# A change to a kernel

A Trainium2 kernel in Tile for eight cores. Each change is traced through the code before it is run; then its result is given, and at the end why.

## The inputs

From the reference program:

~~~python
kernel_name = 'mk_recurrent_d1_jaxref_r4_507147'
~~~

The reference program's inputs, by name, type and shape, before any split over the cores:

~~~text
L0_attn_x: bfloat16 [8, 1024, 256]
L0_attn_input_weights: bfloat16 [256, 256]
L0_attn_xis: bfloat16 [256]
L0_attn_proj_matrix: bfloat16 [256, 256]
L0_ffn_w1_w: bfloat16 [1024, 256]
L0_ffn_w1_s: bfloat16 [1024]
L0_ffn_w2_w: bfloat16 [1024, 256]
L0_ffn_w2_s: bfloat16 [1024]
L0_ffn_h1_w: bfloat16 [1024, 1024]
L0_ffn_h1_s: bfloat16 [1024]
L0_ffn_h2_w: bfloat16 [1024, 1024]
L0_ffn_h2_s: bfloat16 [1024]
L0_ffn_w3_w: bfloat16 [256, 1024]
L0_ffn_w3_s: bfloat16 [256]
~~~

## The kernel

This version passes the check below.

~~~python
import math
import concourse.bass as bass
from concourse import mybir
from concourse.libnrt import logical_to_physical_core_id
from concourse.masks import make_identity
from concourse.replica_groups import get_dma_mask_from_physical
BF = mybir.dt.bfloat16
F32 = mybir.dt.float32
ACT = mybir.ActivationFunctionType
ALU = mybir.AluOpType
ET = mybir.EngineType
CORES = ("core_a", "core_b", "hbm")
CHUNKS = [[0, 1], [2, 3], [4], [5], [6], [7]]
XI = [[0, 1, 2, 3], [4, 6, 5, 7]]
A11, A12, NA22, S1, S2, S3, S4 = range(7)
def input_shard_spec():
    return {
        "L0_attn_x": (CORES, None, None),
        "L0_ffn_h1_w": (("core_a", "core_b"), "hbm"),
        "L0_ffn_h2_w": (("core_a", "core_b"), "hbm"),
        "L0_ffn_h2_s": (("core_a", "core_b"),),
        "L0_ffn_w3_w": (None, CORES),
        "L0_attn_input_weights": (CORES, None),
    }
def kernel(tc, ins, outs):
    nc = tc.nc
    x, out = ins["L0_attn_x"], outs[0]
    w1, w2 = ins["L0_ffn_w1_w"], ins["L0_ffn_w2_w"]
    h1w, h2w, w3 = ins["L0_ffn_h1_w"], ins["L0_ffn_h2_w"], ins["L0_ffn_w3_w"]
    xis = ins["L0_attn_xis"]
    V, G, S, PE = nc.vector, nc.gpsimd, nc.scalar, nc.tensor
    with (
        tc.sbuf_pool(name="const", bufs=1) as cp,
        tc.sbuf_pool(name="work", bufs=2) as wp,
        tc.psum_pool(name="ps", bufs=8) as pp,
    ):
        def ps_f32():
            return pp.tile([128, 512], F32, name="ps", tag="ps")
        def ps_bf():
            return pp.tile([128, 1024], BF, name="psb", tag="ps")
        def flat(ap):
            return ap.rearrange("p a b -> p (a b)")
        ident = cp.tile([128, 128], BF, name="ident")
        x_sb = cp.tile([128, 8, 256], BF, name="x_sb")
        w12_sb = cp.tile([128, 16, 256], BF, name="w12_sb", tag="hB0")
        w1_sb, w2_sb = w12_sb[:, 0:8, :], w12_sb[:, 8:16, :]
        pj_sb = cp.tile([128, 2, 256], BF, name="pj_sb")
        iw_sb = cp.tile([32, 256], BF, name="iw_sb")
        h1_sb = cp.tile([128, 2, 512], BF, name="h1_sb")
        h2_sb = cp.tile([128, 2, 512], BF, name="h2_sb")
        w3_sb = cp.tile([128, 2, 128], BF, name="w3_sb")
        sca_sb = cp.tile([16, 128], BF, name="sca_sb")
        scb_sb = cp.tile([14, 128], BF, name="scb_sb")
        xis_bc = cp.tile([128, 256], BF, name="xis_bc")
        xv = x[0].rearrange("(p i) d -> p i d", i=8)
        w1v = w1.rearrange("(t p) d -> p t d", p=128)
        w2v = w2.rearrange("(t p) d -> p t d", p=128)
        nc.sync.dma_start(out=x_sb[:, 0:2, :], in_=xv[:, 0:2, :])
        S.dma_start(out=x_sb[:, 2:4, :], in_=xv[:, 2:4, :])
        nc.sync.dma_start(out=w1_sb[:, 0:4, :], in_=w1v[:, 0:4, :])
        nc.sync.dma_start(out=x_sb[:, 4:8, :], in_=xv[:, 4:8, :])
        S.dma_start(out=w2_sb[:, 0:4, :], in_=w2v[:, 0:4, :])
        nc.sync.dma_start(out=sca_sb[0:8, :], in_=ins["L0_ffn_w1_s"].rearrange("(t p) -> t p", p=128))
        nc.sync.dma_start(out=sca_sb[8:16, :], in_=ins["L0_ffn_w2_s"].rearrange("(t p) -> t p", p=128))
        nc.sync.dma_start(out=w1_sb[:, 4:8, :], in_=w1v[:, 4:8, :])
        nc.sync.dma_start(out=w2_sb[:, 4:8, :], in_=w2v[:, 4:8, :])
        nc.sync.dma_start(out=h1_sb[:], in_=h1w.rearrange("(h q) k -> q h k", h=2))
        nc.sync.dma_start(out=pj_sb[:], in_=ins["L0_attn_proj_matrix"].rearrange("(t p) d -> p t d", p=128))
        nc.sync.dma_start(out=h2_sb[:], in_=h2w.rearrange("(h q) k -> q h k", h=2))
        pid = nc.sync.partition_id()
        pid_act = S.partition_id()
        zero = cp.tile([128, 512], BF, name="zero")
        V.memset(zero[:], 0.0)
        make_identity(nc, ident[:])
        dummy = cp.tile([128, 1], F32, name="dummy")
        eps = cp.tile([128, 1], F32, name="eps")
        V.memset(eps[:], 1e-5)
        S.activation(dummy[:], zero[:, 0:1], ACT.Sqrt)
        w12T = cp.tile([128, 4, 1024], BF, name="w12T", tag="hB1")
        w1T, w2T = w12T[:, 0:2, :], w12T[:, 2:4, :]
        pjT = cp.tile([128, 2, 256], BF, name="pjT")
        iwT = cp.tile([128, 2, 32], BF, name="iwT")
        mine = [cp.tile([128, 1792 + 320 * l], BF, name=f"mine{l}") for l in range(2)]
        ev = [cp.tile([128, 8, 1792 + 320 * l], BF, name=f"ev{l}") for l in range(2)]
        recv = [cp.tile([128, 7, 256 * len(c)], BF, name=f"recv{n}") for n, c in enumerate(CHUNKS)]
        sca = cp.tile([128, 16], F32, name="sca")
        scb = cp.tile([128, 14], F32, name="scb")
        bias2 = cp.tile([128, 2], F32, name="bias2")
        nhab = cp.tile([128, 256], BF, name="nhab")
        xn = cp.tile([128, 8, 256], BF, name="xn", tag="xn")
        y_sb = [cp.tile([128, 256 * len(c)], BF, name=f"y{n}") for n, c in enumerate(CHUNKS)]
        xnT = [cp.tile([128, 2, 512], BF, name=f"xnT{g}") for g in range(2)]
        xsq = [cp.tile([128, 512], BF, name=f"xsq{g}") for g in range(2)]
        feat = [cp.tile([128, 2, 512], BF, name=f"feat{g}") for g in range(2)]
        s_sb = [cp.tile([128, 4, 256], BF, name=f"s{g}") for g in range(2)]
        hA = [cp.tile([128, 8, 512], BF, name=f"hA{g}", tag=f"hA{g}") for g in range(2)]
        def tr(ps_ap, in_ap):
            n = in_ap.shape[0]
            PE.transpose(ps_ap, in_ap, ident[:n, :n])
        mvs, rss = [], []
        sts = {}
        def ln_bn(t):
            sts[t] = wp.tile([128, 6], F32, name=f"st{t}", bufs=1)
            V.bn_stats(sts[t][:], x_sb[:, t, :])
        def ln_rstd(g):
            mv = cp.tile([128, 4, 2], F32, name=f"mv{g}")
            for i in range(4):
                V.bn_aggr(mv[:, i, :], sts[4 * g + i][:])
            rs = cp.tile([128, 4], F32, name=f"rs{g}")
            S.activation(rs[:], mv[:, :, 1], ACT.Sqrt, bias=eps[:])
            mvs.append(mv)
            rss.append(rs)
        def ln_recip(g):
            V.reciprocal(rss[g][:], rss[g][:])
        def ln_norm(g, i, eng):
            mv, rs = mvs[g], rss[g]
            o, xi = xn[:, 4 * g + i, :], x_sb[:, 4 * g + i, :]
            eng.tensor_scalar(o, xi, mv[:, i, 0:1], rs[:, i : i + 1], ALU.subtract, ALU.mult)
        def xn_transpose(g, eng):
            ps = ps_bf()
            for i in range(4):
                for kt in range(2):
                    tr(ps[:, kt * 512 + i * 128 : kt * 512 + (i + 1) * 128],
                       xn[:, XI[g][i], kt * 128 : (kt + 1) * 128])
            if eng is S:
                S.copy(flat(xnT[g][:]), ps[:])
            else:
                V.tensor_copy(flat(xnT[g][:]), ps[:])
        def w_transpose(src, dst, half, eng):
            ps = ps_bf()
            for kt in range(2):
                for i in range(4):
                    tr(ps[:, kt * 512 + i * 128 : kt * 512 + (i + 1) * 128],
                       src[:, 4 * half + i, kt * 128 : (kt + 1) * 128])
            o = dst[:, :, half * 512 : (half + 1) * 512]
            iv = ps[:].rearrange("p (a b) -> p a b", a=2)
            if eng is S:
                S.copy(o, iv)
            else:
                V.tensor_copy(o, iv)
        raws = {}
        def h_transpose(l, src):
            ps = ps_bf()
            for k in range(4):
                for h in range(2):
                    o = (2 * k + h) * 128
                    tr(ps[:, o : o + 128], src[:, h, k * 128 : (k + 1) * 128])
            raws[l] = cp.tile([128, 1024], BF, name=f"raw{l}", tag="raw")
            V.tensor_copy(raws[l][:], ps[:])
        def h_pieces(l, eng):
            m = mine[l][:, 0:1792].rearrange("p (a b) -> p a b", a=7)
            def blkv(b):
                return m[:, b, :].rearrange("p (k c) -> p k c", k=2)
            rv = raws[l][:].rearrange("p (j c h r) -> p h c j r", j=2, c=2, h=2)
            a11, a12, a21, a22 = rv[:, 0, 0], rv[:, 0, 1], rv[:, 1, 0], rv[:, 1, 1]
            eng.tensor_copy(blkv(A11), a11)
            eng.tensor_copy(blkv(A12), a12)
            eng.tensor_tensor(blkv(S1), a21, a22, ALU.add)
            eng.tensor_tensor(blkv(S3), a11, a21, ALU.subtract)
            eng.tensor_tensor(blkv(S2), blkv(S1), a11, ALU.subtract)
            eng.tensor_scalar(blkv(NA22), a22, -1.0, None, ALU.mult)
            eng.tensor_tensor(blkv(S4), a12, blkv(S2), ALU.subtract)
        def stage1_mm(g, i):
            pa, pb = ps_f32(), ps_f32()
            for kt in range(2):
                PE.matmul(pa[:], w1T[:, kt, i * 128 : (i + 1) * 128], xnT[g][:, kt, :],
                          start=kt == 0, stop=kt == 1)
            for kt in range(2):
                PE.matmul(pb[:], w2T[:, kt, i * 128 : (i + 1) * 128], xnT[g][:, kt, :],
                          start=kt == 0, stop=kt == 1)
            return pa, pb
        def stage1_post(g, i, pab):
            pa, pb = pab
            sil = wp.tile([128, 512], F32, name="sil", bufs=2)
            S.activation(sil[:], pa[:], ACT.Silu, scale=sca[:, i : i + 1])
            V.scalar_tensor_tensor(hA[g][:, i, :], pb[:], sca[:, 8 + i : 9 + i], sil[:], ALU.mult, ALU.mult)
        def stage1_tile(g, i):
            stage1_post(g, i, stage1_mm(g, i))
        Ts = {}
        def t_tiles(key):
            Ts[key] = [wp.tile([128, 4, 256], BF, name=f"T{n}") for n in range(4)]
        def t_ops(key, src, k0):
            t1, t2, t3, t4 = (t[:, k0 : k0 + 2, :] for t in Ts[key])
            sv = src[:].rearrange("p (k h) n -> p h k n", h=2)[:, :, k0 : k0 + 2, :]
            b11, b12, b21, b22 = sv[:, 0, :, 0:256], sv[:, 0, :, 256:512], sv[:, 1, :, 0:256], sv[:, 1, :, 256:512]
            V.tensor_tensor(t1, b12, b11, ALU.subtract)
            V.tensor_tensor(t2, b22, t1, ALU.subtract)
            V.tensor_tensor(t3, b22, b12, ALU.subtract)
            V.tensor_tensor(t4, t2, b21, ALU.subtract)
        def unit(l, g, src, dst, key, ts, c0, w):
            n = len(ts)
            T1, T2, T3, T4 = (t[:, :, c0 : c0 + w] for t in Ts[key])
            sv = src[:].rearrange("p (k h) n -> p h k n", h=2)
            B11, B21 = sv[:, 0, :, c0 : c0 + w], sv[:, 1, :, c0 : c0 + w]
            B22 = sv[:, 1, :, 256 + c0 : 256 + c0 + w]
            P, Q, R, W = ps_f32(), ps_f32(), ps_f32(), ps_f32()
            e = ev[l][:, :, 0:1792].rearrange("p r (b k c) -> p r b k c", b=7, k=2)
            def mm(bank, blk, rhs, first):
                for ti, t in enumerate(ts):
                    for kt in range(4):
                        PE.matmul(bank[:, ti * w : (ti + 1) * w], e[:, 2 * t + kt // 2, blk, kt % 2, :],
                                  rhs[:, kt, :], start=first and ti == 0 and kt == 0, stop=True,
                                  skip_group_check=True)
            def act(half, c, ap, tis=None):
                if l:
                    a, b = (0, n) if tis is None else (tis[0], tis[-1] + 1)
                    o = dst[:].rearrange("p (k h) n -> p h k n", h=2)[:, half, ts[a] : ts[b - 1] + 1, c + c0 : c + c0 + w]
                    S.activation(o, ap[:, a * w : b * w].rearrange("p (k n) -> p k n", k=b - a), ACT.Gelu)
                    return
                for ti, t in enumerate(ts):
                    if tis is None or ti in tis:
                        j = 2 * t + half
                        S.activation(dst[:, j, c + c0 : c + c0 + w], ap[:, ti * w : (ti + 1) * w], ACT.Gelu,
                                     scale=scb[:, j : j + 1])
            m1 = wp.tile([128, 512], F32, name="m1", bufs=1)
            u2 = wp.tile([128, 512], F32, name="u2")
            u3 = wp.tile([128, 512], F32, name="u3", bufs=1)
            c22 = wp.tile([128, 512], F32, name="c22", bufs=1)
            mm(P, A11, B11, True)
            V.tensor_copy(m1[:], P[:])
            mm(Q, S2, T2, True)
            V.tensor_tensor(u2[:], Q[:], m1[:], ALU.add)
            mm(P, A12, B21, False)
            act(0, 0, P)
            yield
            mm(Q, S3, T3, False)
            V.tensor_tensor(u3[:], Q[:], m1[:], ALU.add)
            yield
            mm(R, S1, T1, True)
            V.tensor_tensor(c22[:], R[:], u3[:], ALU.add)
            act(1, 256, c22)
            yield
            mm(W, NA22, T4, True)
            V.tensor_tensor(u3[:], W[:], u3[:], ALU.add)
            act(1, 0, u3)
            yield
            mm(R, S4, B22, False)
            for hh in range(2):
                V.tensor_tensor(u2[:, hh * 256 : (hh + 1) * 256], R[:, hh * 256 : (hh + 1) * 256],
                                u2[:, hh * 256 : (hh + 1) * 256], ALU.add)
                act(0, 256, u2, range(hh * n // 2, (hh + 1) * n // 2))
        def run(*a, mid=()):
            for n, _ in enumerate(unit(*a)):
                if n < len(mid):
                    mid[n]()
        def feats_mm(g):
            sq1 = wp.tile([128, 512], BF, name="sq1")
            G.tensor_tensor(xsq[g][:], xnT[g][:, 0, :], xnT[g][:, 0, :], ALU.mult)
            G.tensor_tensor(sq1[:], xnT[g][:, 1, :], xnT[g][:, 1, :], ALU.mult)
            G.tensor_tensor(xsq[g][:], xsq[g][:], sq1[:], ALU.add)
        def feats(g):
            for r in range(2):
                ps = ps_f32()
                for kt in range(2):
                    PE.matmul(ps[:], pjT[:, kt, r * 128 : (r + 1) * 128], xnT[g][:, kt, :],
                              start=kt == 0, stop=False)
                PE.matmul(ps[:], nhab[:, r * 128 : (r + 1) * 128], xsq[g][:], start=False, stop=True)
                S.activation(feat[g][:, r, :], ps[:], ACT.Exp, scale=scb[:, 10 + r : 11 + r])
        def attn(g):
            for t2 in range(2):
                ps = ps_f32()
                for t in range(2):
                    for r in range(2):
                        PE.matmul(ps[:, t * 256 : (t + 1) * 256],
                                  feat[g][:, r, (2 * t2 + t) * 128 : (2 * t2 + t + 1) * 128],
                                  ev[1][:, :, 2048 + 32 * r : 2080 + 32 * r], start=r == 0, stop=r == 1)
                V.tensor_copy(flat(s_sb[g][:, 2 * t2 : 2 * t2 + 2, :]), ps[:])
        EVEN, ODD = (0, 2, 4, 6), (1, 3, 5, 7)
        def last_mm(t, hsrc, ks, ps=None, d0=0, d1=256):
            first = ps is None
            if first:
                ps = ps_f32()
            for n, kt in enumerate(ks):
                PE.matmul(ps[:, d0:d1], hsrc[:, kt, t * 128 : (t + 1) * 128],
                          ev[1][:, kt, 1792 + d0 : 1792 + d1],
                          start=first and n == 0, stop=not first and n == len(ks) - 1, skip_group_check=True)
            return ps
        def last_a(g, t, ps, d0=0, d1=256):
            n = d1 - d0
            th = wp.tile([128, n], F32, name=f"th{n}")
            qq = wp.tile([128, n], F32, name=f"qq{n}")
            S.activation(th[:], ps[:, d0:d1], ACT.Tanh, scale=0.5)
            V.tensor_tensor(qq[:], ps[:, d0:d1], s_sb[g][:, t, d0:d1], ALU.mult)
            return th, qq, d0, d1
        def last_b(g, t, tq):
            th, qq, d0, d1 = tq
            sg = wp.tile([128, d1 - d0], BF, name=f"sg{d1 - d0}")
            V.scalar_tensor_tensor(sg[:], th[:], 1.0, qq[:], ALU.add, ALU.mult)
            return sg, d0, d1
        def last_c(g, t, sgd):
            sg, d0, d1 = sgd
            tt = XI[g][t]
            n = next(n for n, c in enumerate(CHUNKS) if tt in c)
            o = CHUNKS[n].index(tt) * 256
            V.tensor_tensor(y_sb[n][:, o + d0 : o + d1], sg[:], x_sb[:, tt, d0:d1], ALU.add)
        def last2_a(g, tiles, hsrc):
            pss = [last_mm(t, hsrc, ODD, last_mm(t, hsrc, EVEN)) for t in tiles]
            return [last_a(g, t, ps) for t, ps in zip(tiles, pss)]
        def last2_b(g, tiles, tqs):
            sgs = [last_b(g, t, tq) for t, tq in zip(tiles, tqs)]
            for t, sg in zip(tiles, sgs):
                last_c(g, t, sg)
        with tc.collective(
            replica_groups=[list(range(8))],
            shared_outs=[e[:] for e in ev] + [r[:] for r in recv],
            sems=2 + len(CHUNKS),
        ) as cc:
            def gather(l):
                cc.remote_dma_broadcast_einops(
                    ev[l][:], mine[l][:], remote_sem=cc.sems[l],
                    repeat="R p f -> S p R f",
                )
            def gather_wait(l):
                cc.wait_inc(cc.sems[l], 16, acquire=[ev[l][:]])
            def send(cs):
                for arm in tc.SwitchCoreId([ET.Pool]):
                    r = arm.logical % 8
                    dst = logical_to_physical_core_id(arm.logical - r, arm.node_id_4)
                    inc = 0
                    for q in range(1, 8):
                        src = logical_to_physical_core_id(arm.logical - r + q, arm.node_id_4)
                        inc += get_dma_mask_from_physical(src, dst).bit_count()
                    for c in cs:
                        if r:
                            cc.remote_dma(
                                recv[c][:, r - 1, :], y_sb[c][:], remote_sem=cc.sems[2 + c],
                                pid=dst % 8, routing_id=arm.pa.rid,
                                dma_engine_mask=get_dma_mask_from_physical(int(arm) % 128, dst),
                            )
                        else:
                            cc.wait_inc(cc.sems[2 + c], inc, acquire=[recv[c][:]])
            def store(c):
                n = len(CHUNKS[c])
                t0 = CHUNKS[c][0]
                ov = out.rearrange("r (p i) d -> p r i d", i=8)[:, :, t0 : t0 + n, :]
                S.dma_start(out=ov[:, 0], in_=y_sb[c][:].rearrange("p (i d) -> p i d", i=n), cond=pid_act == 0)
                nc.sync.dma_start(out=ov[:, 1:8],
                                  in_=recv[c][:].rearrange("p r (i d) -> p r i d", i=n),
                                  cond=pid == 0)
            with tc.manual_schedule(engines={ET.PE, ET.Activation, ET.DVE, ET.Pool}):
                ps = ps_f32()
                for i in range(7):
                    PE.matmul(ps[:], zero[:, 0:128], zero[:], start=True, stop=True)
                for t in range(4):
                    ln_bn(t)
                ln_rstd(0)
                ln_recip(0)
                G.dma_start(out=scb_sb[0:8, :], in_=ins["L0_ffn_h1_s"].rearrange("(t p) -> t p", p=128))
                G.dma_start(out=scb_sb[8:10, :], in_=ins["L0_ffn_h2_s"].rearrange("(t p) -> t p", p=128))
                G.dma_start(out=scb_sb[10:12, :], in_=xis.rearrange("(t p) -> t p", p=128))
                G.dma_start(out=scb_sb[12:14, :], in_=ins["L0_ffn_w3_s"].rearrange("(t p) -> t p", p=128))
                G.dma_start(out=iw_sb[:], in_=ins["L0_attn_input_weights"][:, :])
                G.dma_start(out=w3_sb[:], in_=w3.rearrange("(t p) k -> p t k", p=128))
                G.dma_start(out=xis_bc[:], in_=xis.rearrange("(o d) -> o d", o=1).to_broadcast([128, 256]))
                for i in range(4):
                    ln_norm(0, i, V)
                w_transpose(w1_sb, w1T, 0, S)
                w_transpose(w2_sb, w2T, 0, S)
                pst = ps_bf()
                tr(pst[:, :16], sca_sb[:])
                xn_transpose(0, V)
                w_transpose(w1_sb, w1T, 1, S)
                for t in range(4, 8):
                    ln_bn(t)
                ln_rstd(1)
                ln_recip(1)
                V.tensor_copy(sca[:], pst[:, :16])
                m0 = stage1_mm(0, 0)
                w_transpose(w2_sb, w2T, 1, V)
                m1 = stage1_mm(0, 1)
                h_transpose(0, h1_sb)
                m2 = stage1_mm(0, 2)
                for i, m in enumerate((m0, m1, m2)):
                    stage1_post(0, i, m)
                for i in range(4):
                    ln_norm(1, i, G)
                h_pieces(0, G)
                gather(0)
                stage1_tile(0, 3)
                stage1_tile(0, 4)
                pst = ps_bf()
                tr(pst[:, :14], scb_sb[:])
                V.tensor_copy(scb[:], pst[:, :14])
                V.tensor_scalar(bias2[:], scb[:, 10:12], 2.0, -math.log(512.0), ALU.mult, ALU.add)
                for t in range(2):
                    V.tensor_scalar(h2_sb[:, t, :], h2_sb[:, t, :], scb[:, 8 + t : 9 + t], None, ALU.mult)
                for t in range(2):
                    V.tensor_scalar(w3_sb[:, t, :], w3_sb[:, t, :], scb[:, 12 + t : 13 + t], None, ALU.mult)
                stage1_tile(0, 5)
                xn_transpose(1, S)
                stage1_tile(0, 6)
                stage1_tile(0, 7)
                feats_mm(0)
                feats_mm(1)
                G.tensor_scalar(nhab[:], xis_bc[:], -0.5, None, ALU.mult)
                t_tiles("A0")
                iwsq = cp.tile([128, 2, 32], BF, name="iwsq")
                for i in range(8):
                    stage1_tile(1, i)
                    if i == 0:
                        t_ops("A0", hA[0], 0)
                    if i == 1:
                        t_ops("A0", hA[0], 2)
                    if i == 2:
                        h_transpose(1, h2_sb)
                    if i == 4:
                        ps = ps_bf()
                        for kt in range(2):
                            for n in range(2):
                                o = kt * 256 + n * 128
                                tr(ps[:, o : o + 128], pj_sb[:, n, kt * 128 : (kt + 1) * 128])
                            tr(ps[:, 512 + kt * 32 : 544 + kt * 32], iw_sb[:, kt * 128 : (kt + 1) * 128])
                        V.tensor_copy(flat(pjT[:]), ps[:, 0:512])
                        V.tensor_copy(flat(iwT[:]), ps[:, 512:576])
                        V.tensor_tensor(iwsq[:], iwT[:], iwT[:], ALU.mult)
                        V.tensor_tensor(iwsq[:, 0, :], iwsq[:, 0, :], iwsq[:, 1, :], ALU.add)
                    if i == 5:
                        ps = ps_bf()
                        for t in range(2):
                            tr(ps[:, t * 128 : (t + 1) * 128], w3_sb[:, t, :])
                        V.tensor_copy(mine[1][:, 1792:2048], ps[:, 0:256])
                h_pieces(1, G)
                gather_wait(0)
                hB = [cp.tile([128, 8, 512], BF, name=f"hB{g}", tag=f"hB{g}") for g in range(2)]
                ps = ps_f32()
                for r in range(2):
                    o = ps[:, r * 32 : (r + 1) * 32]
                    for kt in range(2):
                        PE.matmul(o, pjT[:, kt, r * 128 : (r + 1) * 128], iwT[:, kt, :], start=kt == 0, stop=False)
                    PE.matmul(o, nhab[:, r * 128 : (r + 1) * 128], iwsq[:, 0, :], start=False, stop=True)
                for r in range(2):
                    S.activation(mine[1][:, 2048 + 32 * r : 2080 + 32 * r], ps[:, r * 32 : (r + 1) * 32], ACT.Exp,
                                 scale=scb[:, 10 + r : 11 + r], bias=bias2[:, r : r + 1])
                gather(1)
                gather_wait(1)
                feats(0)
                feats(1)
                U0, U1, ALL = (0, 1), (2, 3), (0, 1, 2, 3)
                t_tiles("A1")
                run(0, 0, hA[0], hB[0], "A0", U0, 0, 256, mid=[lambda: t_ops("A1", hA[1], 0)])
                run(0, 0, hA[0], hB[0], "A0", U1, 0, 256, mid=[lambda: t_ops("A1", hA[1], 2)])
                t_tiles("B0")
                run(0, 1, hA[1], hB[1], "A1", U0, 0, 256, mid=[lambda: t_ops("B0", hB[0], 0)])
                run(0, 1, hA[1], hB[1], "A1", U1, 0, 256, mid=[lambda: t_ops("B0", hB[0], 2)])
                hC = [cp.tile([128, 8, 512], BF, name=f"hC{g}", tag=f"hA{g}") for g in range(2)]
                t_tiles("B1")
                run(1, 0, hB[0], hC[0], "B0", U0, 0, 256, mid=[lambda: t_ops("B1", hB[1], 0), lambda: None, lambda: attn(0)])
                run(1, 0, hB[0], hC[0], "B0", U1, 0, 256, mid=[lambda: t_ops("B1", hB[1], 2), lambda: None, lambda: attn(1)])
                ua = unit(1, 1, hB[1], hC[1], "B1", ALL, 0, 128)
                ub = unit(1, 1, hB[1], hC[1], "B1", ALL, 128, 128)
                next(ua)
                t01 = last2_a(0, (0, 1), hC[0])
                next(ua)
                next(ua)
                next(ua)
                last2_b(0, (0, 1), t01)
                t23 = last2_a(0, (2, 3), hC[0])
                next(ua, None)
                next(ub)
                last2_b(0, (2, 3), t23)
                t45 = last2_a(1, (0, 2), hC[1])
                next(ub)
                s4 = last_b(1, 0, t45[0])
                s5 = last_b(1, 2, t45[1])
                next(ub)
                last_c(1, 0, s4)
                last_c(1, 2, s5)
                next(ub)
                next(ub, None)
                q1 = last_a(1, 1, last_mm(1, hC[1], ODD, last_mm(1, hC[1], EVEN)))
                p3 = last_mm(3, hC[1], ODD, None, 0, 128)
                p4 = last_mm(3, hC[1], ODD, None, 128, 256)
                s1 = last_b(1, 1, q1)
                q3 = last_a(1, 3, last_mm(3, hC[1], EVEN, p3, 0, 128), 0, 128)
                last_c(1, 1, s1)
                q4 = last_a(1, 3, last_mm(3, hC[1], EVEN, p4, 128, 256), 128, 256)
                s3 = last_b(1, 3, q3)
                s4 = last_b(1, 3, q4)
                last_c(1, 3, s3)
                last_c(1, 3, s4)
            for cs in ([0], [1], [2, 3], [4, 5]):
                send(cs)
                for c in cs:
                    store(c)
~~~

## The check

Each version is built for the chip and then run in the instruction-level simulator with its race detector on. The run must end, and the outputs must be finite and agree with the reference within bounds. A version can fail by a data race, a semaphore race, a deadlock, NaN or inf, wrong values, a read of memory that it has not written, or a refusal by the build. The simulator fills memory that was never written with NaN and refuses most reads of bytes that still belong to an earlier tile. Tile gives a tile its slot at its first write; tiles of one tag take their slots in the order in which the code first writes them, while other ready work may be reordered; a deadlock over slots is found when the kernel is built.

## Change 1, to the kernel above

~~~diff
--- before.py
+++ after.py
@@ -187,7 +187,7 @@
             V.tensor_tensor(t2, b22, t1, ALU.subtract)
             V.tensor_tensor(t3, b22, b12, ALU.subtract)
             V.tensor_tensor(t4, t2, b21, ALU.subtract)
-        def unit(l, g, src, dst, key, ts, c0, w):
+        def unit(l, g, src, dst, key, ts, c0, w, fin=False):
             n = len(ts)
             T1, T2, T3, T4 = (t[:, :, c0 : c0 + w] for t in Ts[key])
             sv = src[:].rearrange("p (k h) n -> p h k n", h=2)
@@ -226,19 +226,31 @@
             mm(Q, S3, T3, False)
             V.tensor_tensor(u3[:], Q[:], m1[:], ALU.add)
             yield
-            mm(R, S1, T1, True)
-            V.tensor_tensor(c22[:], R[:], u3[:], ALU.add)
-            act(1, 256, c22)
+            def q22():
+                mm(R, S1, T1, True)
+                V.tensor_tensor(c22[:], R[:], u3[:], ALU.add)
+                if not fin:
+                    act(1, 256, c22)
+            def q21():
+                mm(W, NA22, T4, True)
+                c = wp.tile([128, 512], F32, name="m1", bufs=1) if fin else u3
+                V.tensor_tensor(c[:], W[:], u3[:], ALU.add)
+                act(1, 0, c)
+            (q21 if fin else q22)()
             yield
-            mm(W, NA22, T4, True)
-            V.tensor_tensor(u3[:], W[:], u3[:], ALU.add)
-            act(1, 0, u3)
+            (q22 if fin else q21)()
             yield
+            if fin:
+                act(1, 256, c22)
             mm(R, S4, B22, False)
-            for hh in range(2):
-                V.tensor_tensor(u2[:, hh * 256 : (hh + 1) * 256], R[:, hh * 256 : (hh + 1) * 256],
-                                u2[:, hh * 256 : (hh + 1) * 256], ALU.add)
-                act(0, 256, u2, range(hh * n // 2, (hh + 1) * n // 2))
+            m = 4 if fin else 2
+            cw = 512 // m
+            for hh in range(m):
+                V.tensor_tensor(u2[:, hh * cw : (hh + 1) * cw], R[:, hh * cw : (hh + 1) * cw],
+                                u2[:, hh * cw : (hh + 1) * cw], ALU.add)
+                act(0, 256, u2, range(hh * n // m, (hh + 1) * n // m))
+                if fin and hh == 1:
+                    yield
         def run(*a, mid=()):
             for n, _ in enumerate(unit(*a)):
                 if n < len(mid):
@@ -447,7 +459,7 @@
                 run(1, 0, hB[0], hC[0], "B0", U0, 0, 256, mid=[lambda: t_ops("B1", hB[1], 0), lambda: None, lambda: attn(0)])
                 run(1, 0, hB[0], hC[0], "B0", U1, 0, 256, mid=[lambda: t_ops("B1", hB[1], 2), lambda: None, lambda: attn(1)])
                 ua = unit(1, 1, hB[1], hC[1], "B1", ALL, 0, 128)
-                ub = unit(1, 1, hB[1], hC[1], "B1", ALL, 128, 128)
+                ub = unit(1, 1, hB[1], hC[1], "B1", ALL, 128, 128, True)
                 next(ua)
                 t01 = last2_a(0, (0, 1), hC[0])
                 next(ua)
@@ -466,13 +478,15 @@
                 last_c(1, 0, s4)
                 last_c(1, 2, s5)
                 next(ub)
+                p1 = last_mm(1, hC[1], ODD, last_mm(1, hC[1], EVEN))
+                next(ub)
+                q1 = last_a(1, 1, p1)
                 next(ub, None)
-                q1 = last_a(1, 1, last_mm(1, hC[1], ODD, last_mm(1, hC[1], EVEN)))
+                s1 = last_b(1, 1, q1)
                 p3 = last_mm(3, hC[1], ODD, None, 0, 128)
                 p4 = last_mm(3, hC[1], ODD, None, 128, 256)
-                s1 = last_b(1, 1, q1)
+                last_c(1, 1, s1)
                 q3 = last_a(1, 3, last_mm(3, hC[1], EVEN, p3, 0, 128), 0, 128)
-                last_c(1, 1, s1)
                 q4 = last_a(1, 3, last_mm(3, hC[1], EVEN, p4, 128, 256), 128, 256)
                 s3 = last_b(1, 3, q3)
                 s4 = last_b(1, 3, q4)
~~~

### Trace

1. The hunks in order.
 - `unit(..., fin=False)`: a new ninth parameter.
 - Body of `unit`: the fifth and sixth products become closures `q22` (bank R, tile `c22`) and `q21` (bank W, result in `u3`, or for `fin` in a new `wp` tile named "m1", bufs=1). With `fin`, `q21` runs first, and `act(1, 256, c22)` moves behind the fourth yield. The closing loop runs m = 4 or 2 trips of cw = 512 // m columns, with an extra yield after hh == 1 for `fin`.
 - `ub` is built with `True`.
 - Tail: `p1` is issued after the fourth `next(ub)`. A fifth `next(ub)` is added, then `q1`, then `next(ub, None)`. `s1` and `last_c(1, 1, s1)` move around `p3` and `p4`.

2. Units without `fin`. `(q21 if fin else q22)()` runs q22: R, c22 = R + u3, act(1,256). Then q21: W, `c` is `u3`, u3 = W + u3 in place, act(1,0). With m = 2 and cw = 256 the loop ranges are as before. The added yield is guarded by `fin`, so there are still four yields. `run` and the five `next(ua...)` calls see the same sequence. This part is equivalent to the old text.

3. Yields of `ub`.
 - next 1: P, Q, P again, act(0,0).
 - next 2: u3 = Q + m1.
 - next 3: q21.
 - next 4: q22.
 - next 5: act(1,256), R with S4, trips hh = 0 and 1.
 - next 6: trips 2 and 3, then the end.

 The caller has a `next(ub)` after the fifth `next(ua, None)`, one after t45, one after s5, one after `last_c(1, 2, s5)`, one after `p1`, and finally `next(ub, None)`. That is six. The fifth stops on the yield at hh == 1, so no StopIteration escapes.

4. Does swapping q21 and q22 spoil `u3`? The old code overwrote u3 with W + u3 only after c22 had read it. With q21 first, an in-place write would feed c22 a wrong value. For `fin`, `c = wp.tile([128, 512], F32, name="m1", bufs=1)` receives W + u3 and u3 keeps Q + m1. q22 then computes R + u3 from the intact value, so c22 matches the old sum.

5. Does the new "m1" tile wait for ever, or take live bytes? The one slot holds m1 of `ub`. Its accesses are `V.tensor_copy(m1[:], P[:])`, the u2 add in next 1 and the u3 add in next 2. All are on DVE, in code before q21's add in next 3. The old tile's release therefore depends only on earlier instructions, and nothing names m1 afterwards. `c` is written in full, 512 columns, before `act(1, 0, c)` reads it. It has the same shape and dtype, so the slot does not grow. No later unit asks for "m1".

6. Are the operands legal? `V.tensor_tensor(c[:], W[:], u3[:], ALU.add)` has one PSUM input, one SBUF input and an SBUF output. The Trainium skill's PSUM page allows VectorE at most one tensor input from PSUM, so this fits. The 128-column adds of R and u2 have the same form.

7. The loop with m = 4, n = 4, w = 128, cw = 128. Trip 0 adds columns 0:128, with range(0, 1). Trip 1 adds 128:256, with range(1, 2). Trip 3 adds 384:512, with range(3, 4). In `act`, l = 1 gives a, b = hh, hh + 1, so the source is `ap[:, hh*128:(hh+1)*128]` with k = 1. The destination is k index hh alone, [128, 1, 128] on both sides. The four trips cover j = 0, 2, 4, 6 at columns 384:512 once each.

8. Does `p1` read hC[1] too early? It reads token columns 128:256 for all eight j. Even j come from act(0, 0, P) with c0 = 128, in next 1. Odd j come from act(1, 0, c), in next 3. Both precede `p1`, which follows next 4. Moving q21 ahead supplies the odd half, and Tile orders PE behind those ACT writes.

9. `p3` and `p4` read ODD j at columns 384:512. These are written by act(1,256,c22), now in next 5, before `p3`. The EVEN parts in q3 and q4 need all four act(0,256) trips, and next 6 precedes them. c22 is written in next 4 and read in next 5, with no other writer of its single slot in between.

10. PSUM. R opens with start at q22, and p1's matmuls come between R's two products. Could p1's start clear R's bits? R is still held until the last u2 add, so p1 has another of the eight slots, and `first_mm` clears only its own bank. Then `mm(R, S4, B22, False)` adds to S1·T1 after c22's read of R, a WAR that Tile tracks.

 W is now first written before R. Slots go at first write, so this only changes the order. The order is P, Q, two for t45, W, R, p1, p3, p4. P is done after act(0,0), Q after u3, the t45 banks after `last_a`, W after c's add, and p1 after `q1`. At p4 at most p3 and p4 need to be held, R's last read being earlier in the code. Every release lies before the write that may need it, so no cycle forms over eight banks.

11. Small work tiles. `q1` takes th256 and qq256 (bufs=2). The t45 pair was read by s4 and s5 after next 2. sg256 of s4 and s5 was read by the two `last_c` calls before next 4, so s1 finds a free slot. th128, qq128 and sg128 are used twice with two buffers. q1 needs `s_sb[1]` row 1, written by `attn(1)` earlier.

12. Does the manual order on the engines deadlock? Each dependency of a moved instruction (act(1,256) on c22, q1 on p1, s1 on q1, last_c on s1) points backward in the code, so queues following it cannot close a cycle. `last_c(1, 1, s1)` fills the chunk of tile 6 before `send`. Semaphores and gathers are unaltered.

13. Weighing. No step left a fault. The riskiest access is the read of u3 by c22 after q21, closed by the separate `c` tile under `fin`. Next is p1's early read of the odd rows, closed by q21 in next 3. The forecast is that the version will pass.

Verdict before the run: it passes the check (chance of passing: 94 in 100).

### Result

The version passed the check.

## Why change 1 passed

A near version deadlocked:

~~~text
concourse.bass_interp.DeadlockException: Deadlock detected!
Tile u3_1285 (needed by I-1406, InstTensorTensor from kernel.py::238) is waiting for a slot of tag 'u3' (without tag= or offset=, a tile's tag is its name) of pool 'work' (bufs=1); all of that tag's slots are held by u3_1283.
If the tiles on a line above must be live at the same time, raise bufs= for their tag or give some of them another tag.
Core 0, ins I-1407, InstActivation from kernel.py::208 deadlocked waiting for instruction I-1406, InstTensorTensor from kernel.py::238 to complete in instruction I-1407
[cut]
~~~

From that version to this one:

~~~diff
--- before.py
+++ after.py
@@ -217,5 +217,4 @@
             u3 = wp.tile([128, 512], F32, name="u3", bufs=1)
             c22 = wp.tile([128, 512], F32, name="c22", bufs=1)
-            c21 = wp.tile([128, 512], F32, name="u3", bufs=1) if fin else None
             mm(P, A11, B11, True)
             V.tensor_copy(m1[:], P[:])
@@ -235,5 +234,5 @@
             def q21():
                 mm(W, NA22, T4, True)
-                c = c21 if fin else u3
+                c = wp.tile([128, 512], F32, name="m1", bufs=1) if fin else u3
                 V.tensor_tensor(c[:], W[:], u3[:], ALU.add)
                 act(1, 0, c)
~~~

With `fin`, the order of `q21` and `q22` is swapped, so `u3` must survive until `V.tensor_tensor(c22[:], R[:], u3[:], ALU.add)`. The sum W + u3 therefore needs memory other than `u3`. The line that keeps this right is `c = wp.tile([128, 512], F32, name="m1", bufs=1) if fin else u3`. The last reader of `m1` is `V.tensor_tensor(u3[:], Q[:], m1[:], ALU.add)`, which comes earlier on the same engine, so that slot's release depends only on earlier instructions.

The near version named the tile "u3", also with bufs=1. Its message says `u3_1285`, needed by I-1406, an InstTensorTensor, waits for tag 'u3' while `u3_1283` holds every slot. Likely I-1406 is the W + u3 add in `q21`, and I-1407, the waiting activation, is `act(1, 0, c)`. The new tile's first write also reads the old `u3`, and the `c22` add queued behind it reads `u3` again. The slot could not be freed before the write that needed it.

The rule comes from the message and the check's text: tiles of one tag share its bufs slots, and a tile takes its slot at its first write. Creating `c21` early was not itself the fault.

The trace in hindsight. The forecast was right. Steps 4 and 5 decided it: the first shows why `u3` must stay intact, the second that the "m1" slot has no reader left when `q21` writes it. Recounted: six `next(ub)` calls meet five yields and the end; four trips of 128 columns cover 512; `p1` reads columns 128:256 and `p3` and `p4` read 384:512, all written before. The pass settles the slot doubt of steps 5 and 11, which is found when the kernel is built, and the bank doubt of step 10; the run in the simulator settles nothing about the chip. Step 5 did not try the name "u3" for the new tile; only the near run shows that case.

To carry over. When a reordering gives an in-place result its own tile, check that the tag chosen has a slot whose last reader comes before the new tile's first write; with bufs=1, the tag of an operand still to be read closes a cycle.
